# A change to a kernel

A Trainium2 kernel in Tile. Each change is traced through the code before it is run; then its result is given, and at the end why.

## The inputs

The reference program's inputs, by name, type and shape:

~~~text
x: float32 [8, 2048, 64]
adj: int32 [2048, 2048]
L0_gnn_W: float32 [64, 64]
L0_gnn_a: float32 [128, 1]
L0_gnn_node_weights: float32 [2048]
L0_gnn_node_bias: float32 [2048]
L0_gnn_ln_gamma: float32 [64]
L0_gnn_ln_beta: float32 [64]
L1_gnn_w0: float32 [1, 1]
L1_gnn_b0: float32 [1]
L1_gnn_wa: float32 [64]
L1_gnn_ba: float32 [64]
L2_gnn_W_self: float32 [64, 64]
L2_gnn_b_self: float32 [64]
L2_gnn_W_neigh: float32 [64, 64]
L2_gnn_b_neigh: float32 [64]
L2_gnn_ln_gamma: float32 [64]
L2_gnn_ln_beta: float32 [64]
L3_gnn_Wh: float32 [4, 64, 64]
L3_gnn_bh: float32 [4, 64]
L3_gnn_Wo: float32 [64, 256]
L3_gnn_bo: float32 [64]
L3_gnn_gamma: float32 [64]
L3_gnn_beta: float32 [64]
~~~

## The kernel

This version passes the check below. Parts that the changes do not touch are left out, as marked.

~~~python
from contextlib import ExitStack
import concourse.bass as bass
import concourse.tile as tile
from concourse import mybir
from concourse.masks import make_identity
from concourse._compat import with_exitstack
F32 = mybir.dt.float32
BF16 = mybir.dt.bfloat16
F16 = mybir.dt.float16
FP8 = mybir.dt.float8e4
I32 = mybir.dt.int32
U32 = mybir.dt.uint32
AF = mybir.ActivationFunctionType
ALU = mybir.AluOpType
AX = mybir.AxisListType
PSUM = bass.MemoryType.PSUM
P = 128
EPS = 1e-5
NEG = -(2.0**100)
LIFT = 60.0
LEVEL = 15.0
S_MAX = 60.0
RSQRT = float(0x5F3759DF)
@with_exitstack
def kernel_body(ctx: ExitStack, tc: tile.TileContext, ins: dict, out: bass.AP):
    nc = tc.nc
    x, adj = ins["x"], ins["adj"]
    B, N, D = x.shape
    NT = N // P
    BD = B * D
    NP = B // 2
    CW = 512
    NCH = N // CW
    TPC = CW // P
    HN = ins["L3_gnn_Wh"].shape[0]
    GN = 64
    GB = 32
    NG = P // GN
    GS = 5
    GE = GS * P
    SL = 24
    WINDOWS = [(0, 20), (10, 32), (20, 44), (32, 54), (44, 64)]
    def blocks_of(s):
        a, b = WINDOWS[s]
        return [(k, max(a, k * GB), min(b, (k + 1) * GB)) for k in range(GN // GB) if a < (k + 1) * GB and b > k * GB]
    FIRST_OF = [min(s for s in range(GS) if any(x[0] == k for x in blocks_of(s))) for k in range(GN // GB)]
    LAST_OF = [max(s for s in range(GS) if any(x[0] == k for x in blocks_of(s))) for k in range(GN // GB)]
    TOGETHER = ((0, 3), (1, 4), (2,))
    QS = [(s, x[0]) for s in range(GS) for x in blocks_of(s)]
    NQ = len(QS)
    MID = GS // 2
    FROM = [QS.index((s, WINDOWS[s][0] // GB)) * GB + WINDOWS[s][0] % GB for s in range(GS)]
    def node_block(g, k):
        return slice(g * GN + k * GB, g * GN + (k + 1) * GB)
    const = ctx.enter_context(tc.tile_pool(name="const", bufs=1))
    ident = const.tile([P, P], F32, name="ident")
# ... lines 57 to 67 left out
    def over(v, shape):
        for _ in shape[1:-1]:
            v = v.unsqueeze(1)
        return v.to_broadcast(shape)
# ... lines 72 to 80 left out
        pt = psp.tile([P, NP, P], F32, name="pt")
# ... lines 82 to 124 left out
    X = main.tile([P, NT, B, D], F32, name="X")
    deg = main.tile([P, NT], F32, name="deg")
    own_edge = main.tile([P, NT], F32, name="own_edge")
    listed = main.tile([P, NT], F32, name="listed")
    offs = main.tile([P, NT], F32, name="offs")
    ends = main.tile([P, NT], F32, name="ends")
    room = main.tile([P, 2], F32, name="room")
    SelT = main.tile([P, NT, GE], FP8, name="SelT")
    Sel = main.tile([P, NT, NG, NQ, GB], FP8, name="Sel")
    src = main.tile([P, NT, GS, NG], U32, name="src")
    bounds = main.tile([P, 3], F32, name="bounds")
    group = main.tile([P, NG], F16, name="group")
# ... lines 137 to 248 left out
    before = aw.tile([P, P], F32, name="before")
    nc.gpsimd.iota(before, pattern=[[1, P]], base=0, channel_multiplier=-1, allow_small_or_imprecise_dtypes=True)
# ... lines 251 to 272 left out
    for it in range(NT):
# ... lines 274 to 278 left out
        nc.scalar.activation(on, key, AF.Sign, accum_out=deg[:, it:it + 1])
        for c in range(NCH if it < DENSE else 0):
            pt = aps.tile([P, TPC, P], F32, name="pt")
# ... lines 282 to 332 left out
        nc.vector.tensor_scalar(at_, at_, float(N), None, op0=ALU.min)
# ... lines 334 to 337 left out
    wk = l0.enter_context(tc.tile_pool(name="l0k", bufs=2))
    ps_e = l0.enter_context(tc.tile_pool(name="l0pse", bufs=2, space=PSUM))
    ps_o = l0.enter_context(tc.tile_pool(name="l0pso", bufs=3, space=PSUM))
    ps_w = l0.enter_context(tc.tile_pool(name="l0psw", bufs=1, space=PSUM))
    held, zs, stats = {}, {}, {}
    def fetch(it):
        hs = wk.tile([P, GS * NG, B, D], F32, name="hs")
# ... lines 345 to 359 left out
        hs, self_, pe = held[it]
# ... lines 361 to 368 left out
        hs, self_, w, wm = held[it]
        po = ps_o.tile([P, BD], F32, name="po")
        pd = ps_w.tile([P, B], F32, name="pd")
# ... lines 372 to 385 left out
    def divide(it):
        po, pd = held.pop(it)
        rd = wk.tile([P, B], F32, name="rd")
        nc.vector.reciprocal(rd, pd)
        z = zs[it] = po.rearrange("p (b d) -> p b d", d=D)
        for b in range(B):
            nc.scalar.activation(z[:, b], z[:, b], AF.Copy, scale=rd[:, b:b + 1])
# ... lines 393 to 400 left out
        zs[it] = z, e
# ... lines 402 to 409 left out
        own = slice(it % 2 * B, it % 2 * B + B)
# ... lines 411 to 434 left out
    with ExitStack() as l1:
        wp = l1.enter_context(tc.tile_pool(name="l1w", bufs=1))
        wk = l1.enter_context(tc.tile_pool(name="l1k", bufs=2))
        pa = l1.enter_context(tc.tile_pool(name="l1pa", bufs=8, space=PSUM))
        HB = B // 2
# ... lines 440 to 452 left out
        R = wp.tile([P, NT, 3, 2, 2, HB * D], BF16, name="R")
# ... lines 454 to 472 left out
                rest = pw.tile([P, 2 * BD], F32, name="rest")
# ... lines 474 to 487 left out
                rec = wk.tile([P, HB * D], F32, name="rec")
# ... lines 489 to 497 left out
        with tc.tile_pool(name="l1r", bufs=2) as pw:
# ... lines 499 to 505 left out
        for it in range(FIRST):
            finish(it, sums[it])
        gk = l1.enter_context(tc.tile_pool(name="l1g", bufs=8))
# ... lines 509 to 537 left out
        for k, (it, jt) in enumerate(steps):
# ... lines 539 to 551 left out
    f3w = fast.enter_context(tc.tile_pool(name="f3w", bufs=1))
    recs = f3w.tile([P, NT, B], F32, name="recs")
    last_recs = f3w.tile([P, HN, B], F32, name="last_recs")
    RD = 2 * HN * NP
    recT = f3w.tile([RD, P], F32, name="recT")
    few = f3w.tile([RD, NT], F32, name="few")
# ... lines 558 to 560 left out
    def misc(shape):
        return ps_m.tile(shape, F32, name="pm")
# ... lines 563 to 566 left out
    mean_row = f3w.tile([P, P], F32, name="mean_row")
    nc.vector.memset(mean_row, 1.0 / (B * P))
    shift = f3w.tile([P, 1], F32, name="shift")
    keep = f3w.tile([P, 2], F32, name="keep")
# ... lines 571 to 575 left out
    def turn_nodes(it):
# ... lines 577 to 585 left out
    def load_weights(h):
# ... lines 587 to 590 left out
        for k in range(2):
            half = slice(k * D, (k + 1) * D)
# ... lines 593 to 595 left out
    def prepare(h):
        wb, ob = blocks[h]
        for k in range(2):
            half = slice(k * D, (k + 1) * D)
# ... lines 600 to 615 left out
    def set_shifts():
        pm = misc([P, HN])
        nc.tensor.matmul(pm, mean_row, self_sc, start=True, stop=True)
# ... lines 619 to 623 left out
    with ExitStack() as l2:
        wp = l2.enter_context(tc.tile_pool(name="l2w", bufs=1))
        wk = l2.enter_context(tc.tile_pool(name="l2k", bufs=2))
# ... lines 627 to 640 left out
        nc.vector.tensor_scalar(r_deg, deg, 1.0, None, op0=ALU.max)
# ... lines 642 to 647 left out
        with ExitStack() as turned:
            tk = turned.enter_context(tc.tile_pool(name="l2t", bufs=2))
            ps = turned.enter_context(tc.tile_pool(name="l2ps", bufs=2, space=PSUM))
            pa = turned.enter_context(tc.tile_pool(name="l2py", bufs=2, space=PSUM))
            for t in turns:
                xT = tk.tile([P, NP, P], F32, name="xT")
                transposed(xT, X[:, t], ps)
                py = pa.tile([P, NP, 2, P], F32, name="py")
# ... lines 656 to 665 left out
                rest = tk.tile([P, NP, P], F32, name="rest", bufs=3)
# ... lines 667 to 670 left out
        gk = l2.enter_context(tc.tile_pool(name="l2g", bufs=8))
        pa = l2.enter_context(tc.tile_pool(name="l2pa", bufs=4, space=PSUM))
# ... lines 673 to 685 left out
        def scaled(to, v, stats, k, b):
            rstd, nmr = stats
            own = slice(k * B + b, k * B + b + 1)
            nc.scalar.activation(to[:, b], v[:, b], AF.Identity, scale=rstd[:, own], bias=nmr[:, own])
        def both(v, stats, k, b, on_dve):
            rstd, nmr = stats
            for i, b_ in enumerate((b, b + 1, b + B // 2, b + B // 2 + 1)):
                own = slice(k * B + b_, k * B + b_ + 1)
# ... lines 694 to 751 left out
        def finish(it):
# ... lines 753 to 755 left out
            if not together:
                together.append((small.tile([P, 4, NP, 6], F32, name="l2_st")[:, 0:sizes[0]], []))
# ... lines 758 to 779 left out
        def add_edges(n):
# ... lines 781 to 784 left out
            for (s, g), rs in rss[n].items():
                for k, _, _ in blocks_of(s):
                    nodes = node_block(g, k)
                    nc.tensor.matmul(sums[it][nodes], selfs[it][:, g, QS.index((s, k))], rs, start=(c == 0), stop=(c == len(TOGETHER) - 1))
            if c == len(TOGETHER) - 1:
                finish(it)
        beside = {**{2 + 4 * h: (prepare, h) for h in range(HN)}, 64: (turn_nodes, 0),
# ... lines 792 to 820 left out
    ptab = dram.tile([N, 3 * BD], BF16, name="ptab")
    ktab = dram.tile([N + 1, BE], F32, name="ktab")
    no_row(ktab)
    utab = dram.tile([NT, P, BD], F32, name="utab")
    dtab = dram.tile([NT, RD, P], F32, name="dtab")
    itab = dram.tile([NT, RD, P], F32, name="itab")
    bo = rows("bo", ins["L3_gnn_bo"], f3w)
# ... lines 828 to 834 stand in the diff
        ps_m = heads.enter_context(tc.tile_pool(name="f3psm", bufs=1, space=PSUM))
        hbs = [wk.tile([P, NP, 2 * E], F32, name=f"hb{k}", bufs=1) for k in range(2)]
        for hb in hbs:
            for end in (0, 2 * E - 1):
                nc.gpsimd.memset(hb[:, :, end:end + 1], 1.0)
        Us, os, xss, xsTs, ws, pos, h2s, zs, dTs, Rs, hTs = ({} for _ in range(11))
        def quarters(W, v, hs):
            pq = ps_s.tile([P, 2, 2, 2, P], F32, name="pscore")
            for n, h in enumerate(hs):
                for k in range(2):
                    own = slice(k * D, (k + 1) * D)
                    for j in range(2):
                        to = own if j == 0 else slice((1 - k) * D, (2 - k) * D)
                        nc.tensor.matmul(pq[to, j, n].rearrange("p a n -> p (a n)"), W[own, h, own],
                                         v(h)[own, 2 * j:2 * j + 2].rearrange("p a n -> p (a n)"), start=True, stop=True)
            return pq
        def sides(it, h0):
            pu = quarters(G, lambda h: xTs[it].rearrange("p (a n) -> p a n", n=P), (h0, h0 + 1))
            if h0 == 0:
                Us[it] = wk.tile([P, NP, HN, P], F32, name="U")
            U = Us[it].rearrange("p (j a) h n -> p j a h n", j=2)
            nc.scalar.copy(U[:, :, :, h0], pu[:, :, 0])
            nc.vector.tensor_copy(U[:, :, :, h0 + 1], pu[:, :, 1])
        TURN = (0, 2, 1, 4, 3)
        steps = [(it, g, s) for it in range(NT) for g in range(NG) for s in TURN]
        OPEN, CLOSE = (0, 2), (1, 3)
        def fetch(k):
            it, g, s = steps[k]
            xss[k] = gk.tile([P, BD], F32, name="xs")
            gather(xss[k], xtab, it, s, g)
        def turn(k):
            pt = ps_t.tile([P, NP, P], F32, name="pt")
            for p in range(NP):
                nc.tensor.transpose(pt[:, p], xss[k][:, p * P:(p + 1) * P], ident)
            xsTs[k] = wk.tile([P, NP, P], F32, name="xsT", bufs=3)
            nc.scalar.copy(xsTs[k], pt)
        def score(k):
            it, g, s = steps[k]
            i0, ni = g * GN + WINDOWS[s][0], WINDOWS[s][1] - WINDOWS[s][0]
            pscore = ps_s.tile([P, 2, CW], F32, name="pscore")
            xsT = xsTs.pop(k)
            for p in range(NP):
                for k_ in range(2):
                    half = slice(k_ * D, (k_ + 1) * D)
                    f0 = p * HN * ni
                    nc.tensor.matmul(pscore[:, k_, f0:f0 + HN * ni].rearrange("p (h i) -> p h i", i=ni),
                                     xsT[half, p], Us[it][half, p, :, i0:i0 + ni], start=True, stop=True)
            w = ws[k] = wk.tile([P, 2, NP, HN, ni], F32, name="w", bufs=4)
            nc.scalar.activation(w.rearrange("p k a h i -> p k (a h i)"), pscore[:, :, 0:NP * HN * ni], AF.Exp)
            edge = Sel[:, it, g].rearrange("p q n -> p (q n)")[:, FROM[s]:FROM[s] + ni].unsqueeze(1).to_broadcast([P, NP * 2 * HN, ni])
            wt = w.rearrange("p k a h i -> p (k a h) i")
            nc.vector.scalar_tensor_tensor(wt, wt, 3.0e38, edge, op0=ALU.min, op1=ALU.mult)
        def back(k):
            it, g, s = steps[k]
            xs, w = xss.pop(k), ws.pop(k)
            for blk, a, b in blocks_of(s):
                if s == OPEN[blk]:
                    pos[it, g, blk] = ps_o.tile([P, NP, HN, GB], F32, name="po")
                po = pos[it, g, blk]
                for p in range(NP):
                    for k_ in range(2):
                        half = slice(k_ * D, (k_ + 1) * D)
                        f0 = p * P + k_ * D
                        nc.tensor.matmul(po[half, p, :, a - blk * GB:b - blk * GB], xs[:, f0:f0 + D],
                                         w[:, k_, p, :, a - WINDOWS[s][0]:b - WINDOWS[s][0]],
                                         start=(s == OPEN[blk] and p == 0), stop=(s == CLOSE[blk] and p == NP - 1))
            for blk, a, b in blocks_of(s):
                if s == CLOSE[blk]:
# ... lines 903 to 909 stand in the diff
                dTs[it] = wk.tile([2 * HN * NP, P], F32, name="dT")
                nc.sync.dma_start(dTs[it], dtab[it])
        def invert(it):
            dT = dTs.pop(it)
            rT = wk.tile([RD, P], F32, name="rT")
            nc.vector.reciprocal(rT, dT)
            nc.sync.dma_start(itab[it], rT)
            nc.vector.tensor_scalar(recT, rT, 2.0**-115, None, op0=ALU.is_ge)
            nc.vector.scalar_tensor_tensor(recT, rT, 2.0**60, recT, op0=ALU.is_le, op1=ALU.mult, accum_out=few[:, it:it + 1])
            R = Rs[it] = wk.tile([P, HN, 2, 2, P], F32, name="R", bufs=1)
            rows_of = itab[it].rearrange("(k h j a) i -> k h j (a i)", k=2, h=HN, j=2)
            for q in range(2):
                for j in range(2):
# ... lines 923 to 945 stand in the diff
                z = zs[it, h - h % 2]
                for k in range(2):
                    own = slice(k * D, (k + 1) * D)
                    for j in range(2):
# ... lines 950 to 956 stand in the diff
            hT = hTs.pop(it)
            ph = misc([P, NP, P])
            for p in range(NP):
                nc.tensor.transpose(ph[:, p], hT[:, p // 2, p % 2], ident)
            h2s[it] = wk.tile([P, B, D], F32, name="h2")
            nc.scalar.copy(h2s[it].rearrange("p b d -> p (b d)"), ph.rearrange("p a n -> p (a n)"))
            with_bo(it, nc.gpsimd)
        def with_bo(it, eng):
            hb = hbs[it % 2]
            eng.tensor_tensor(hb[:, :, 1:1 + P].rearrange("p a (k d) -> p a k d", d=D), h2s[it].rearrange("p (a k) d -> p a k d", k=2),
                              over(bo, [P, NP, 2, D]), ALU.add)
            nc.sync.dma_start(ktab[it * P:(it + 1) * P, :], hb.rearrange("p a e -> p (a e)"))
            if it == 0:
                sq = wk.tile([P, BD], F32, name="h2h", bufs=1)
                nc.scalar.activation(sq, h2s[it].rearrange("p b d -> p (b d)"), AF.Square, accum_out=shift)
        def wo_products(it, h, pool=None):
            z = zs[it, h - h % 2]
            ph = pool.tile([P, NP, P], F32, name="pscore") if pool else misc([P, NP, P])
            for p in range(NP):
# ... lines 976 to 982 stand in the diff
            elif h < HN - 1:
                nc.vector.tensor_tensor(h2s[it], h2s[it], dst, ALU.add)
            else:
                so_far = h2s[it]
                h2 = h2s[it] = wk.tile([P, B, D], F32, name="h2")
                HB = B // 2
                nc.vector.tensor_tensor(h2[:, 0:HB], so_far[:, 0:HB], dst[:, 0:HB], ALU.add)
# ... lines 990 to 1012 stand in the diff
            for k in range(2):
                half = slice(k * D, (k + 1) * D)
                nc.sync.dma_start(U2[it % 2][half, :, k], utab[it, half, :].rearrange("p (a n) -> p a n", n=P))
            selTb = pool.tile([P, GE], BF16, name="selTb")
            nc.scalar.activation(selTb, SelT[:, it], AF.Copy)
            self_ = pool.tile([P, NG, 2, GB], F32, name="self_", **kw)
            q = QS.index((MID, 0))
# ... lines 1020 to 1027 stand in the diff
        AHEAD = 7
        with tc.manual_schedule(engines=engines):
            for h in range(0, HN, 2):
                sides(0, h)
            turn_nodes(1)
            for k in range(AHEAD):
                fetch(k)
            turn(0)
            turn(1)
            score(0)
            for k in range(len(steps) + 1):
                if k + AHEAD < len(steps):
                    fetch(k + AHEAD)
                if k + 2 < len(steps):
                    turn(k + 2)
                it, j = divmod(k, PER)
                for f, t, *a in beside.get(j, ()):
                    if 0 <= it + t < (NT if t > 0 else NT - 1):
                        f(it + t, *a)
                if k + 1 < len(steps):
# ... lines 1048 to 1066 stand in the diff
        fk = fifth.enter_context(tc.tile_pool(name="f5k", bufs=2))
        ps_t = fifth.enter_context(tc.tile_pool(name="f5pst", bufs=2, space=PSUM))
        ps_s = fifth.enter_context(tc.tile_pool(name="f5pss", bufs=2, space=PSUM))
# ... lines 1070 to 1093 stand in the diff
            hs = hss[u] = gk.tile([P, NG, B, E], F32, name="hs")
            for g in range(NG):
                gather(hs[:, g].rearrange("p b e -> p (b e)"), ktab, it, s, g)
        def pairs(v):
            return v.rearrange("p g (a k) e -> p g a (k e)", k=2)[:, :, :, 1:1 + P]
# ... lines 1099 to 1105 stand in the diff
                    for g in range(NG):
                        nodes = slice(g * GN, (g + 1) * GN)
                        nc.tensor.matmul(pe[:, g].rearrange("p b d -> p (b d)"), selTb[nodes, s * P:(s + 1) * P],
                                         hi[nodes, q], start=(q == 0), stop=(q == 2))
                return
            hsT = hsTs[u] = fk.tile([P, NG, NP, P], F32, name="hsT", bufs=3)
            for g in range(NG):
# ... lines 1113 to 1125 stand in the diff
                nc.vector.tensor_tensor(pr.rearrange("p g (a k) d -> p g a (k d)", k=2),
                                        pes.pop(u).rearrange("p g (a k) d -> p g a (k d)", k=2), pairs(hs), ALU.mult)
                nc.vector.tensor_reduce(sc, pr.rearrange("p k b d -> p (k b) d"), AX.X, ALU.add)
                ws[u] = fk.tile([P, NG * B], F32, name="w_mid")
                nc.scalar.activation(ws[u], sc, AF.Exp, bias=shift)
                return
            k = blocks_of(s)[0][0]
            hsT = hsTs.pop(u)
            U = U2[it % 2]
            pscore = ps_s.tile([P, NG, B, GB], F32, name="ps2")
            for g in range(NG):
                nc.tensor.matmul(pscore[:, g].rearrange("p b i -> p (b i)"), nodes_of[it][1][:, s * P:(s + 1) * P],
                                 bar[:, g, k].rearrange("p b i -> p (b i)"), start=True, stop=False)
                for p in range(NP):
                    nc.tensor.matmul(pscore[:, g, 2 * p:2 * p + 2], hsT[:, g, p], U[:, p, :, node_block(g, k)],
                                     start=False, stop=(p == NP - 1))
# ... lines 1142 to 1162 stand in the diff
                                             wx[:, g, j * B // 2:(j + 1) * B // 2].rearrange("p b e -> p (b e)"), start=first, stop=last)
                return
            k = blocks_of(s)[0][0]
# ... lines 1166 to 1173 stand in the diff
            for k in range(2):
                nc.vector.reciprocal(rd[:, :, :, k], po[:, :, :, k * (2 * E - 1)])
            z = zs[it] = fk.tile([P, B, D], F32, name="z", bufs=6)
            z4 = z.rearrange("p (j a k) d -> p j a k d", j=2, a=2)
            po = po[:, :, :, 1:1 + P].rearrange("p j a (k d) -> p j a k d", d=D)
            nc.vector.tensor_tensor(z4[:, 0], po[:, 0], along(rd[:, 0]), ALU.mult)
            for k in range(2):
                nc.vector.tensor_tensor(z4[:, 1, :, 1 - k], po[:, 1, :, k], along(rd[:, 1, :, k]), ALU.mult)
            leaky(it)
        def leaky(it):
            nc.vector.scalar_tensor_tensor(zs[it], zs[it], 0.2, zs[it], op0=ALU.mult, op1=ALU.max)
        PAIRED = NT - 2
        def take_stats(it):
            stats[it] = norm_stats([zs[it], zs[it + 1]] if it < PAIRED else [zs[it]])
        def normalise(it):
            if it < PAIRED:
                rstd, nmr = stats[it - it % 2]
                own = slice(it % 2 * B, it % 2 * B + B)
                normed([zs[it]], (rstd[:, own], nmr[:, own]))
                return
            rstd, nmr = stats[it]
            for b in range(B):
                v, r, n = zs[it][:, b], rstd[:, b:b + 1], nmr[:, b:b + 1]
# ... lines 1197 to 1200 left out
        def with_gamma(it):
            z = zs[it]
            eng = nc.gpsimd if it < PAIRED else nc.vector
            eng.tensor_tensor(z, z, over(g3, z.shape), ALU.mult)
        def with_x(it):
            z = zs[it]
            eng = nc.vector if it % 2 or it >= PAIRED else nc.gpsimd
            eng.tensor_tensor(z, z, X[:, it], ALU.add)
# ... lines 1209 to 1214 stand in the diff
        sooner = {-3: [(divide, 0)], 2: [(divide, 1)], 3: [(take_stats, 0)], 4: [(normalise, 0)],
                  5: [(with_gamma, 0), (with_x, 0), (normalise, 1)], 6: [(with_gamma, 1)], 7: [(with_x, 1), (take_stats, 0)],
                  8: [(store, 0)], 9: [(store, 1)]}
        alone = {2: [divide], 3: [take_stats, normalise], 4: [with_gamma, with_x, take_stats], 5: [store]}
        PER = GS
        AHEAD = 5
        last = len(units) - 1
        with tc.manual_schedule(engines=engines):
            for u in range(AHEAD):
                fetch(u)
            turn(0)
            turn(1)
            score(0)
# ... lines 1228 to 1235 stand in the diff
                        if k % (2 * PER) == 0 and t0 * PER <= k < t1 * PER:
                            for f, n in fs:
                                f(k // PER + n)
                for j, fs in alone.items():
                    k = u - j - PER + 1
# ... lines 1241 to 1279 stand in the diff
        nc.vector.tensor_reduce(sb, pb, AX.X, ALU.add)
        nc.vector.tensor_copy(flag, sb)
        bad = nc.values_load(flag[0:1, 0:1], min_val=0, max_val=P * (5 + 5 * NT))
    fast.close()
    with tc.If(bad > 0), ExitStack() as anyway:
        main = anyway.enter_context(tc.tile_pool(name="gmain", bufs=1))
        small = anyway.enter_context(tc.tile_pool(name="gsmall", bufs=2))
        neg_id_bf = main.tile([P, P], BF16, name="neg_id_bf")
        nc.vector.tensor_scalar_mul(neg_id_bf, ident, NEG)
        minus_id = main.tile([P, P], F32, name="minus_id")
        nc.vector.tensor_scalar_mul(minus_id, ident, -1.0)
# ... lines 1291 to 1294 left out
        X = main.tile([P, NT, B, D], F32, name="X")
# ... lines 1296 to 1299 left out
        MT = main.tile([P, NT, N], FP8, name="MT")
# ... lines 1301 to 1305 left out
        with tc.tile_pool(name="adjp", bufs=3) as ap_, tc.tile_pool(name="adjps", bufs=4, space=PSUM) as aps:
            for it in range(NT):
# ... lines 1308 to 1310 left out
                nc.vector.tensor_scalar(off, at, 0, None, op0=ALU.is_le)
                nc.vector.tensor_reduce(n_off[:, it:it + 1], off, AX.X, ALU.add)
                for c in range(NCH):
                    pt = aps.tile([P, TPC, P], F32, name="pt")
                    for k in range(TPC):
                        j0 = (c * TPC + k) * P
                        nc.tensor.matmul(pt[:, k], off[:, j0:j0 + P], ident_bf, start=True, stop=True)
                    dst = MT[:, c * TPC:(c + 1) * TPC, it * P:(it + 1) * P]
# ... lines 1319 to 1322 left out
                own = ap_.tile([P, P], F32, name="own")
                nc.vector.tensor_tensor(own, at[:, it * P:(it + 1) * P], ident, ALU.add)
                nc.vector.tensor_scalar(Md[:, it], own, 0.0, None, op0=ALU.is_le, saturate=False)
            deg = small.tile([P, NT], F32, name="deg")
# ... lines 1327 to 1332 left out
                pr = aps.tile([1, TPC, P], F32, name="pt")
# ... lines 1334 to 1359 left out
        with ExitStack() as l0:
# ... lines 1361 to 1363 left out
            ps = l0.enter_context(tc.tile_pool(name="l0ps", bufs=4, space=PSUM))
            pa = l0.enter_context(tc.tile_pool(name="l0pa", bufs=4, space=PSUM))
# ... lines 1366 to 1384 left out
                ph = ps.tile([P, NP, P], F32, name="pt")
# ... lines 1386 to 1398 left out
            pm8 = ps.tile([B, P], F32, name="pt")
# ... lines 1400 to 1402 left out
            pmb = ps.tile([P, B], F32, name="pt")
# ... lines 1404 to 1416 left out
            pc = ps.tile([1, NP, 2, D], F32, name="pt")
# ... lines 1418 to 1423 left out
            for b in range(B):
# ... lines 1425 to 1427 left out
                    pf = ps.tile([P, TPC, P], F32, name="pt")
# ... lines 1429 to 1433 left out
                for ih in range(2):
# ... lines 1435 to 1444 left out
                    for c in range(2):
# ... lines 1446 to 1448 left out
                        rec = wk.tile([D, CW], F32, name="rec", tag="t2")
# ... lines 1450 to 1452 left out
                if k == 1:
                    for c in range(NCH):
                        pt = ps.tile([P, TPC, P], F32, name="pt")
# ... lines 1456 to 1471 left out
        with ExitStack() as l1:
            wp = l1.enter_context(tc.tile_pool(name="l1w", bufs=1))
            wk = l1.enter_context(tc.tile_pool(name="l1k", bufs=2))
            ps = l1.enter_context(tc.tile_pool(name="l1ps", bufs=3, space=PSUM))
            pa = l1.enter_context(tc.tile_pool(name="l1pa", bufs=4, space=PSUM))
            HB = B // 2
# ... lines 1478 to 1482 left out
            R = wp.tile([P, NT, 2, 2, HB * D], F32, name="R")
            pc = [pa.tile([1, HB * D], F32, name="pa") for _ in range(2)]
            for t in range(NT):
# ... lines 1486 to 1491 left out
                for h in range(2):
                    hs = slice(h * HB * D, (h + 1) * HB * D)
# ... lines 1494 to 1501 left out
            shift = wp.tile([P, BD], F32, name="shift")
            for h in range(2):
# ... lines 1504 to 1506 left out
                for q in range(HB * D // P):
                    pm = ps.tile([P, P], F32, name="pm")
# ... lines 1509 to 1511 left out
                    pb = ps.tile([P, P], F32, name="pm")
# ... lines 1513 to 1520 left out
            for it in range(NT):
                A = wk.tile([P, NT, P], F32, name="A")
                edges(A, it)
                for h in range(2):
                    po = pa.tile([P, 2, HB * D], F32, name="pa")
# ... lines 1526 to 1531 left out
                    rec = wk.tile([P, HB * D], F32, name="rec")
# ... lines 1533 to 1537 left out
        with ExitStack() as l2:
            wp = l2.enter_context(tc.tile_pool(name="l2w", bufs=1))
            wk = l2.enter_context(tc.tile_pool(name="l2k", bufs=2))
            ps = l2.enter_context(tc.tile_pool(name="l2ps", bufs=2, space=PSUM))
            pa = l2.enter_context(tc.tile_pool(name="l2pa", bufs=4, space=PSUM))
# ... lines 1543 to 1565 left out
            for it in range(NT):
                A = wk.tile([P, NT, P], F32, name="A")
                edges(A, it)
                po = pa.tile([P, BD], F32, name="pa")
# ... lines 1570 to 1580 left out
        with ExitStack() as l3:
# ... lines 1582 to 1585 left out
            ps_s = l3.enter_context(tc.tile_pool(name="l3pss", bufs=3, space=PSUM))
            ps_o = l3.enter_context(tc.tile_pool(name="l3pso", bufs=2, space=PSUM))
            ps_m = l3.enter_context(tc.tile_pool(name="l3psm", bufs=1, space=PSUM))
            def misc(shape):
                return ps_m.tile(shape, F32, name="pm")
            M = wp.tile([P, NT, N], FP8, name="M")
            for jt in range(NT):
                pd = misc([P, P])
                nc.tensor.matmul(pd, Md[:, jt], ident_bf, start=True, stop=True)
                nc.vector.tensor_copy(MT[:, jt, jt * P:(jt + 1) * P], pd, saturate=False)
            for it in range(NT):
                for c in range(NCH):
                    pd = ps_s.tile([P, TPC, P], F32, name="pscore")
# ... lines 1599 to 1694 left out
                    po = ps_o.tile([P, CW], F32, name="po")
                    for jt in range(NT):
                        pscore = ps_s.tile([P, CW], F32, name="pscore")
# ... lines 1698 to 1702 left out
                    rec = wk.tile([D, CW], F32, name="rec", bufs=1)
# ... lines 1704 to 1751 left out
    shape = inputs["x"].shape
# ... lines 1753 to 1757 left out
~~~

## The check

Each version is built for the chip and then run in the instruction-level simulator with its race detector on. The run must end, and the outputs must be finite and agree with the reference within bounds. A version can fail by a data race, a semaphore race, a deadlock, NaN or inf, wrong values, a read of memory that it has not written, or a refusal by the build. The simulator fills memory that was never written with NaN and refuses most reads of bytes that still belong to an earlier tile. Tile gives a tile its slot at its first write; tiles of one tag take their slots in the order in which the code first writes them, while other ready work may be reordered; a deadlock over slots is found when the kernel is built. The race detector takes semaphore waits and drains, with what follows from them, as order. Queue order serves between TensorE's matmuls and transposes, except in the row-tile case below; on another engine it does not order a compute instruction's write after an earlier compute instruction's read, whatever the distance. It also counts as data races, when nothing orders them, two engines on one PSUM bank and 32-partition quadrant, reads included; two matmuls from different row tiles of one tiling mode into one bank and quadrant; and two Pool instructions in which different Q7 cores both read or both write the same 16 partitions, the cores being counted from each operand's start partition. A wait on an engine's compute instruction covers its earlier compute instructions. Most reads of SBUF or PSUM bytes last written under another tensor's name are refused, padding included.

## Change 1, to the kernel above

~~~diff
--- before.py
+++ after.py
@@ -828,7 +828,7 @@
     b3 = rows("b3", ins["L3_gnn_beta"], f3w)
     with early, ExitStack() as heads:
         wk = heads.enter_context(tc.tile_pool(name="f3s", bufs=2))
-        gk = heads.enter_context(tc.tile_pool(name="f3g", bufs=12))
+        gk = heads.enter_context(tc.tile_pool(name="f3g", bufs=11))
         ps_t = heads.enter_context(tc.tile_pool(name="f3pst", bufs=1, space=PSUM))
         ps_s = heads.enter_context(tc.tile_pool(name="f3pss", bufs=2, space=PSUM))
         ps_o = heads.enter_context(tc.tile_pool(name="f3pso", bufs=2, space=PSUM))
@@ -903,7 +903,7 @@
                     if (g, blk) == (0, 0):
                         os[it] = wk.tile([P, HN, NP, P], F32, name="o", bufs=1)
                     nc.vector.tensor_copy(os[it][:, :, :, node_block(g, blk)].rearrange("p h a i -> p a h i"), pos.pop((it, g, blk)))
-            if (g, s) == (NG - 1, TURN[-1]):
+            if (g, s) == (NG - 1, TURN[-1]) and it < NT - 1:
                 rows_of = dtab[it].rearrange("(k n) i -> k (n i)", k=2)
                 for k_ in range(2):
                     nc.sync.dma_start(rows_of[k_:k_ + 1], os[it][k_ * D:k_ * D + 1].rearrange("p h a i -> p (h a i)"))
@@ -923,23 +923,27 @@
                     nc.sync.dma_start(R[q * D:(q + 1) * D, :, j].rearrange("p h a i -> p h (a i)"),
                                       rows_of[q if j == 0 else 1 - q, :, j].unsqueeze(0).to_broadcast([D, HN, 2 * P]))
         def last_invert(it):
-            dT = dTs.pop(it)
-            pd = ps_t.tile([P, RD], F32, name="pt")
-            nc.tensor.transpose(pd, dT, ident[0:RD, 0:RD])
-            pd = pd.rearrange("p (k h a) -> p h a k", k=2, h=HN)
+            pd = ps_s.tile([P, 2, CW], F32, name="pscore")
+            for h in range(HN):
+                for p in range(NP):
+                    for k in range(2):
+                        half = slice(k * D, (k + 1) * D)
+                        n = h * NP + p
+                        nc.tensor.matmul(pd[:, k, n:n + 1], os[it][half, h, p], keep[half, 1:2], start=True, stop=True)
+            pd = pd[:, :, 0:HN * NP].rearrange("p k (h a) -> p h a k", h=HN)
             rec = last_recs.rearrange("p h (a k) -> p h a k", k=2)
             nc.vector.reciprocal(rec[:, :, 0:2], pd[:, :, 0:2])
             for k in range(2):
                 nc.vector.reciprocal(rec[:, :, 2:4, k], pd[:, :, 2:4, 1 - k])
         def through_w(it, h0):
             pn = quarters(AT, lambda h: os[it][:, h], (h0, h0 + 1))
-            z = zs[it, h0] = wk.tile([P, 2, 2, 2, P], F32, name="z", bufs=4)
+            z = zs[it, h0] = wk.tile([P, 2, 2, 2, P], F32, name="z")
             flat = "p j h a n -> p (j h a n)"
             nc.scalar.copy(z.rearrange(flat), pn.rearrange(flat))
             nc.vector.scalar_tensor_tensor(z.rearrange(flat), z.rearrange(flat), 0.2, z.rearrange(flat), op0=ALU.mult, op1=ALU.max)
         def divide(it, h0):
             z = zs[it, h0].rearrange("p j h a n -> p j h (a n)")
-            nc.gpsimd.tensor_tensor(z, z, Rs[it][:, h0:h0 + 2].rearrange("p h j a n -> p j h (a n)"), ALU.mult)
+            nc.vector.tensor_tensor(z, z, Rs[it][:, h0:h0 + 2].rearrange("p h j a n -> p j h (a n)"), ALU.mult)
         def wo_all(it):
             ph = ps_s.tile([P, 2, CW], F32, name="pscore")
             for h in range(HN):
@@ -950,7 +954,7 @@
                         to = own if j == 0 else slice((1 - k) * D, (2 - k) * D)
                         nc.tensor.matmul(ph[to, j, 0:2 * P], WoT[own, h, own],
                                          z[own, j, h % 2].rearrange("p a n -> p (a n)"), start=(h == 0), stop=(h == HN - 1))
-            hTs[it] = wk.tile([P, 2, 2, P], F32, name="hT")
+            hTs[it] = wk.tile([P, 2, 2, P], F32, name="hT", bufs=1)
             nc.scalar.copy(hTs[it].rearrange("p j a n -> p j (a n)"), ph[:, :, 0:2 * P])
             nc.sync.dma_start(utab[it], hTs[it].rearrange("p j a n -> p (j a n)"))
         def turn_back(it):
@@ -976,7 +980,7 @@
                 nc.tensor.matmul(ph[:, p], z[:, p // 2, h % 2, p % 2], WoT[:, h], start=True, stop=True)
             return ph
         def add_head(it, h, ph):
-            dst = wk.tile([P, B, D], F32, name="h2h", bufs=1) if h else wk.tile([P, B, D], F32, name="h2")
+            dst = wk.tile([P, B, D], F32, name="h2h" if h else "h2a", bufs=1)
             nc.vector.tensor_tensor(dst, ph.rearrange("p a (k d) -> p (a k) d", k=2), along(last_recs[:, h]), ALU.mult)
             if h == 0:
                 h2s[it] = dst
@@ -990,23 +994,38 @@
                 for k in range(2):
                     nc.vector.tensor_tensor(h2[:, HB + 1 - k::2], so_far[:, HB + k::2], dst[:, HB + k::2], ALU.add)
                 with_bo(it, nc.vector)
+        def turn_last(it):
+                h2 = h2s[it]
                 ph = misc([P, NP, P])
                 for p in range(NP):
                     nc.tensor.transpose(ph[:, p], h2[:, 2 * p:2 * p + 2].rearrange("p b d -> p (b d)"), ident)
-                hTs[it] = wk.tile([P, 2, 2, P], F32, name="hT")
+                hTs[it] = wk.tile([P, 2, 2, P], F32, name="hT", bufs=1)
                 nc.scalar.copy(hTs[it].rearrange("p j a n -> p (j a n)"), ph.rearrange("p a n -> p (a n)"))
                 nc.sync.dma_start(utab[it], hTs[it].rearrange("p j a n -> p (j a n)"))
-        def pieces(it):
+        def pieces(it, eng=nc.gpsimd):
             h2f = h2s[it].rearrange("p b d -> p (b d)")
             hp3 = wk.tile([P, 3, BD], BF16, name="hp3")
             rest = wk.tile([P, BD], F32, name="rest", bufs=1)
             nc.scalar.copy(hp3[:, 0], h2f)
             nc.vector.tensor_tensor(rest, h2f, hp3[:, 0], ALU.subtract)
             nc.scalar.copy(hp3[:, 1], rest)
-            nc.gpsimd.tensor_tensor(hp3[:, 2], rest, hp3[:, 1], ALU.subtract)
+            eng.tensor_tensor(hp3[:, 2], rest, hp3[:, 1], ALU.subtract)
             nc.sync.dma_start(ptab[it * P:(it + 1) * P, :], hp3.rearrange("p k n -> p (k n)"))
-            nc.gpsimd.tensor_tensor(X[:, it], X[:, it], over(b3, [P, B, D]), ALU.add)
-        nodes_of, U2 = {}, []
+            eng.tensor_tensor(X[:, it], X[:, it], over(b3, [P, B, D]), ALU.add)
+        nodes_of = {}
+        U2 = [f3w.tile([P, NP, 2, P], F32, name=f"U2_{k}") for k in range(2)]
+        bar = f3w.tile([P, NG, GN // GB, B, GB], BF16, name="bar")
+        def make_bar():
+            for k in range(2):
+                nc.gpsimd.memset(U2[k], 0.0)
+            not_own = wk.tile([P, GN], F32, name="not_own", bufs=1)
+            nc.vector.tensor_tensor(not_own, ident[:, 0:GN], ident[:, GN:P], ALU.add)
+            nc.vector.tensor_scalar(not_own, not_own, -1.0, -NEG, op0=ALU.add, op1=ALU.mult)
+            nc.vector.memset(bar, 0.0)
+            for g in range(NG):
+                own = slice(g * GN, (g + 1) * GN)
+                for k in range(GN // GB):
+                    nc.vector.tensor_copy(bar[own, g, k], not_own[own, k * GB:(k + 1) * GB].unsqueeze(1).to_broadcast([GN, B, GB]))
         def node_side(it, pool, **kw):
             hi = pool.tile([P, 3, BD], BF16, name="hi")
             nc.sync.dma_start(hi.rearrange("p k n -> p (k n)"), ptab[it * P:(it + 1) * P, :])
@@ -1020,8 +1039,8 @@
             nc.scalar.activation(self_, Sel[:, it, :, q:q + 2], AF.Copy)
             return hi, selTb, self_
         beside = {
-            0: [(divide, -2, 0)], 1: [(divide, -2, 2), (sides, 1, 0)], 2: [(through_w, -1, 0)], 3: [(invert, -1), (through_w, -1, 2)],
-            4: [(wo_all, -2)], 5: [(sides, 1, 2)], 6: [(turn_back, -2)], 7: [(pieces, -2)], 8: [(turn_nodes, 2)],
+            0: [(wo_all, -2)], 1: [(sides, 1, 0)], 2: [(through_w, -1, 0)], 3: [(invert, -1)], 4: [(through_w, -1, 2)],
+            5: [(turn_back, -2)], 6: [(sides, 1, 2)], 7: [(pieces, -2), (turn_nodes, 2)], 8: [(divide, -1, 0)], 9: [(divide, -1, 2)],
         }
         PER = NG * GS
         engines = {mybir.EngineType.PE, mybir.EngineType.Activation, mybir.EngineType.DVE, mybir.EngineType.Pool}
@@ -1048,19 +1067,24 @@
                     score(k + 1)
                 if k:
                     back(k - 1)
+                if k == 3:
+                    make_bar()
+                if k == 2 * PER + 4:
+                    pm = misc([P, 1])
+                    nc.tensor.matmul(pm, mean_row, shift, start=True, stop=True)
+                    nc.vector.tensor_scalar(shift, pm, -1.0, LEVEL, op0=ALU.mult, op1=ALU.add)
             t = NT - 1
-            divide(t - 1, 2)
             through_w(t, 0)
-            wo_all(t - 1)
             through_w(t, 2)
+            last_invert(t)
             turn_back(t - 1)
-            pieces(t - 1)
             ph = wo_products(t, 0)
-            last_invert(t)
             add_head(t, 0, ph)
             for h in range(1, HN):
                 add_head(t, h, wo_products(t, h, ps_s))
-            pieces(t)
+            turn_last(t)
+            pieces(t - 1, nc.vector)
+            pieces(t, nc.vector)
     with ExitStack() as fifth:
         fp = fifth.enter_context(tc.tile_pool(name="f5w", bufs=1))
         gk = fifth.enter_context(tc.tile_pool(name="f5g", bufs=9))
@@ -1070,24 +1094,13 @@
         ps_e = fifth.enter_context(tc.tile_pool(name="f5pse", bufs=1, space=PSUM))
         ps_o = fifth.enter_context(tc.tile_pool(name="f5pso", bufs=1, space=PSUM))
         g3 = rows("g3", ins["L3_gnn_gamma"], fp)
-        pm = ps_t.tile([P, 1], F32, name="pt")
-        nc.tensor.matmul(pm, mean_row, shift, start=True, stop=True)
-        nc.vector.tensor_scalar(shift, pm, -1.0, LEVEL, op0=ALU.mult, op1=ALU.add)
-        for k in range(2):
-            U2.append(fp.tile([P, NP, 2, P], F32, name=f"U2_{k}"))
-            nc.vector.memset(U2[k], 0.0)
         for it in range(2):
             nodes_of[it] = node_side(it, fk, bufs=2)
-        not_own = fp.tile([P, GN], F32, name="not_own")
-        nc.vector.tensor_tensor(not_own, ident[:, 0:GN], ident[:, GN:P], ALU.add)
-        nc.vector.tensor_scalar(not_own, not_own, -1.0, -NEG, op0=ALU.add, op1=ALU.mult)
-        bar = fp.tile([P, NG, GN // GB, B, GB], BF16, name="bar")
-        nc.vector.memset(bar, 0.0)
-        for g in range(NG):
-            own = slice(g * GN, (g + 1) * GN)
-            for k in range(GN // GB):
-                nc.vector.tensor_copy(bar[own, g, k], not_own[own, k * GB:(k + 1) * GB].unsqueeze(1).to_broadcast([GN, B, GB]))
-        units = [(it, s) for it in range(NT) for s in range(GS)]
+        ORDER = (0, MID, 1, 3, 4)
+        BY_ROWS = (MID, 3)
+        BEGIN = [[s for s in ORDER if k in [x[0] for x in blocks_of(s)]][0] for k in range(GN // GB)]
+        END = [[s for s in ORDER if k in [x[0] for x in blocks_of(s)]][-1] for k in range(GN // GB)]
+        units = [(it, s) for it in range(NT) for s in ORDER]
         hss, hsTs, pes, ws, wxs, zs, stats, sums = ({} for _ in range(8))
         def fetch(u):
             it, s = units[u]
@@ -1099,7 +1112,7 @@
         def turn(u):
             it, s = units[u]
             hs = hss[u]
-            if s == MID:
+            if s in BY_ROWS:
                 hi, selTb, _ = nodes_of[it]
                 pe = pes[u] = ps_e.tile([P, NG, B, D], F32, name="pe")
                 for q in range(3):
@@ -1113,13 +1126,10 @@
                 pt = ps_t.tile([P, NP, P], F32, name="pt")
                 for p in range(NP):
                     nc.tensor.transpose(pt[:, p], pairs(hs)[:, g, p], ident)
-                if g and s % 4:
-                    nc.vector.tensor_copy(hsT[:, g], pt)
-                else:
-                    nc.scalar.copy(hsT[:, g], pt)
+                nc.scalar.copy(hsT[:, g], pt)
         def score(u):
             it, s = units[u]
-            if s == MID:
+            if s in BY_ROWS:
                 hs = hss[u]
                 pr = fk.tile([P, NG, B, D], F32, name="pr", bufs=1)
                 sc = fk.tile([P, NG * B], F32, name="sc")
@@ -1142,21 +1152,29 @@
             ws[u] = fk.tile([P, NG, B, GB], F32, name="w2", bufs=3)
             nc.scalar.activation(ws[u].rearrange("p g b i -> p (g b i)"), pscore.rearrange("p g b i -> p (g b i)"), AF.Exp, bias=shift)
         def weigh(u):
-            if units[u][1] != MID:
+            it, s = units[u]
+            if s not in BY_ROWS:
+                return
+            if s != MID:
+                w = fk.tile([P, NG, B, GB], F32, name="w2", bufs=3)
+                own = Sel[:, it, :, QS.index((s, blocks_of(s)[0][0]))]
+                nc.vector.tensor_tensor(w, own.unsqueeze(2).to_broadcast(w.shape),
+                                        ws[u].rearrange("p (g b) -> p g b", g=NG).unsqueeze(3).to_broadcast(w.shape), ALU.mult)
+                ws[u] = w
                 return
             wx = wxs[u] = fk.tile([P, NG, B, E], F32, name="wx", bufs=1)
             nc.vector.tensor_tensor(wx.rearrange("p g b e -> p (g b) e"), hss[u].rearrange("p g b e -> p (g b) e"),
                                     ws[u].unsqueeze(2).to_broadcast([P, NG * B, E]), ALU.mult)
         def back(u):
             it, s = units[u]
-            if s == 0:
+            if s == ORDER[0]:
                 sums[it] = ps_o.tile([P, 2, CW], F32, name="po")
             po = sums[it][:, :, 0:B // 2 * E].rearrange("p j (b e) -> p j b e", e=E)
             hs, w = hss.pop(u), ws.pop(u)
             if s == MID:
                 self_, wx = nodes_of[it][2], wxs.pop(u)
                 for k in range(GN // GB):
-                    first, last = s == FIRST_OF[k], s == LAST_OF[k]
+                    first, last = s == BEGIN[k], s == END[k]
                     for j in range(2):
                         for g in range(NG):
                             nc.tensor.matmul(po[node_block(g, k), j].rearrange("p b e -> p (b e)"), self_[:, g, k],
@@ -1166,8 +1184,8 @@
             for t in range(B):
                 j, b = divmod(t, B // 2)
                 for g in range(NG):
-                    nc.tensor.matmul(po[node_block(g, k), j, b], w[:, g, t], hs[:, g, t], start=(s == FIRST_OF[k] and b == 0),
-                                     stop=(s == LAST_OF[k] and b == B // 2 - 1))
+                    nc.tensor.matmul(po[node_block(g, k), j, b], w[:, g, t], hs[:, g, t], start=(s == BEGIN[k] and b == 0),
+                                     stop=(s == END[k] and b == B // 2 - 1))
         def divide(it):
             po = sums.pop(it)[:, :, 0:B // 2 * E].rearrange("p j (a e) -> p j a e", e=2 * E)
             rd = recs[:, it].rearrange("p (j a k) -> p j a k", j=2, a=2)
@@ -1209,6 +1227,33 @@
         def store(it):
             normalise(it)
             nc.sync.dma_start(out[:, it * P:(it + 1) * P, :].rearrange("b p d -> p b d"), zs[it])
+        nbad = fp.tile([P, 10], F32, name="nbad")
+        chk = fp.tile([P, NT * B], BF16, name="chk")
+        def many_recs(c, rec):
+            recf = rec.rearrange("p t b -> p (t b)")
+            n = recf.shape[1]
+            nc.vector.tensor_scalar(chk[:, 0:n], recf, 2.0**-115, None, op0=ALU.is_ge)
+            nc.vector.scalar_tensor_tensor(chk[:, 0:n], recf, 2.0**60, chk[:, 0:n], op0=ALU.is_le, op1=ALU.mult, accum_out=nbad[:, c:c + 1])
+            nc.vector.tensor_scalar(nbad[:, c:c + 1], nbad[:, c:c + 1], float(n), None, op0=ALU.not_equal)
+        def look():
+            many_recs(8, last_recs)
+            nc.vector.memset(nbad[:, 9:10], 0.0)
+            nc.vector.tensor_reduce(nbad[0:RD, 9:10], few[:, 0:NT - 1], AX.X, ALU.add)
+            nc.vector.tensor_scalar(nbad[0:RD, 9:10], nbad[0:RD, 9:10], float((NT - 1) * P), None, op0=ALU.not_equal)
+            lack = fp.tile([P, 5, NT], F32, name="lack")
+            nc.vector.tensor_tensor(lack[:, 0], listed, deg, ALU.not_equal)
+            nc.vector.tensor_scalar(lack[:, 1], ends, room[:, 1:2], None, op0=ALU.is_gt)
+            nc.vector.tensor_scalar(lack[:, 3], offs, room[:, 0:1], None, op0=ALU.is_lt)
+            crowd = fp.tile([P, NG, GN], F32, name="crowd")
+            nc.vector.tensor_copy(crowd, group.unsqueeze(2).to_broadcast(crowd.shape))
+            pc = ps_t.tile([P, NT], F32, name="pt")
+            nc.tensor.matmul(pc, crowd.rearrange("p g n -> p (g n)"), deg, start=True, stop=True)
+            nc.vector.tensor_scalar(lack[:, 4], pc, float(GE), None, op0=ALU.is_gt)
+            nc.vector.tensor_scalar(lack[:, 2], own_edge, 0.0, None, op0=ALU.is_le)
+            nc.vector.tensor_reduce(nbad[:, 1:6], lack, AX.X, ALU.add)
+            nc.vector.tensor_tensor(bounds[:, 0:1], bounds[:, 0:1], bounds[:, 1:2], ALU.add)
+            nc.vector.tensor_copy(bounds[:, 1:2], bounds[:, 2:3])
+            nc.vector.tensor_scalar(nbad[:, 6:8], bounds[:, 0:2], S_MAX, 1.0, op0=ALU.is_le, op1=ALU.not_equal)
         after = {-3: [(divide, 0)], 2: [(divide, 1)], 3: [(take_stats, 0)],
                  5: [(normalise, 0)], 6: [(with_gamma, 0), (with_x, 0)], 8: [(normalise, 1)], 9: [(with_gamma, 1)],
                  10: [(with_x, 1), (take_stats, 0)], 11: [(store, 0)], 13: [(store, 1)]}
@@ -1228,8 +1273,6 @@
             for u in range(len(units) + 6):
                 if u + AHEAD <= last:
                     fetch(u + AHEAD)
-                if u + 2 <= last:
-                    turn(u + 2)
                 for plan, t0, t1 in ((after, 0, PAIRED - 2), (sooner, PAIRED - 2, PAIRED)):
                     for j, fs in plan.items():
                         k = u - j - 2 * PER + 1
@@ -1241,39 +1284,19 @@
                     if k % PER == 0 and PAIRED * PER <= k < len(units):
                         for f in fs:
                             f(k // PER)
+                if u + 2 <= last:
+                    turn(u + 2)
                 if u <= last:
                     weigh(u)
                 if u + 1 <= last:
                     score(u + 1)
                 if 1 <= u <= last + 1:
                     back(u - 1)
+                if u == 2 * PER:
+                    look()
                 if u % PER == 1 and 1 < u // PER + 1 < NT:
                     nodes_of[u // PER + 1] = node_side(u // PER + 1, fk, bufs=2)
-        nbad = fp.tile([P, 10], F32, name="nbad")
-        chk = fp.tile([P, NT * B], BF16, name="chk")
-        for c, rec in ((0, recs), (8, last_recs)):
-            recf = rec.rearrange("p t b -> p (t b)")
-            n = recf.shape[1]
-            nc.vector.tensor_scalar(chk[:, 0:n], recf, 2.0**-115, None, op0=ALU.is_ge)
-            nc.vector.scalar_tensor_tensor(chk[:, 0:n], recf, 2.0**60, chk[:, 0:n], op0=ALU.is_le, op1=ALU.mult, accum_out=nbad[:, c:c + 1])
-            nc.vector.tensor_scalar(nbad[:, c:c + 1], nbad[:, c:c + 1], float(n), None, op0=ALU.not_equal)
-        nc.vector.memset(nbad[:, 9:10], 0.0)
-        nc.vector.tensor_reduce(nbad[0:RD, 9:10], few[:, 0:NT - 1], AX.X, ALU.add)
-        nc.vector.tensor_scalar(nbad[0:RD, 9:10], nbad[0:RD, 9:10], float((NT - 1) * P), None, op0=ALU.not_equal)
-        lack = fp.tile([P, 5, NT], F32, name="lack")
-        nc.vector.tensor_tensor(lack[:, 0], listed, deg, ALU.not_equal)
-        nc.vector.tensor_scalar(lack[:, 1], ends, room[:, 1:2], None, op0=ALU.is_gt)
-        nc.vector.tensor_scalar(lack[:, 3], offs, room[:, 0:1], None, op0=ALU.is_lt)
-        crowd = fp.tile([P, NG, GN], F32, name="crowd")
-        nc.vector.tensor_copy(crowd, group.unsqueeze(2).to_broadcast(crowd.shape))
-        pc = ps_t.tile([P, NT], F32, name="pt")
-        nc.tensor.matmul(pc, crowd.rearrange("p g n -> p (g n)"), deg, start=True, stop=True)
-        nc.vector.tensor_scalar(lack[:, 4], pc, float(GE), None, op0=ALU.is_gt)
-        nc.vector.tensor_scalar(lack[:, 2], own_edge, 0.0, None, op0=ALU.is_le)
-        nc.vector.tensor_reduce(nbad[:, 1:6], lack, AX.X, ALU.add)
-        nc.vector.tensor_tensor(bounds[:, 0:1], bounds[:, 0:1], bounds[:, 1:2], ALU.add)
-        nc.vector.tensor_copy(bounds[:, 1:2], bounds[:, 2:3])
-        nc.vector.tensor_scalar(nbad[:, 6:8], bounds[:, 0:2], S_MAX, 1.0, op0=ALU.is_le, op1=ALU.not_equal)
+        many_recs(0, recs)
         pb = ps_t.tile([1, 10], F32, name="pt")
         nc.tensor.matmul(pb, ones_col, nbad, start=True, stop=True)
         sb = fp.tile([1, 1], F32, name="sb")
~~~

### Trace

1. Hunks, in order.
 - `gk` goes from 12 to 11 bufs (tag `xs`).
 - `back`: the dtab/dT path now runs only for `it < NT - 1`.
 - `last_invert`: matmuls of `os` with `keep[half, 1:2]` into a two-bank `pscore`. `z` goes from 4 to 2 bufs. `divide` moves from Pool to DVE.
 - `hT` goes to 1 buf, and there is a new tag `h2a`.
 - `turn_last` is split off. `pieces` takes an engine. `U2`, `bar` and `make_bar` move into `f3w`.
 - `beside` is re-timed. `make_bar` runs at k == 3, and the `shift` matmul at k == 2 * PER + 4. The tail is reordered.
 - Fifth phase: the setup is removed, and `ORDER`, `BY_ROWS`, `BEGIN` and `END` are added. `turn`, `score`, `weigh` and `back` follow them. `look` and `many_recs` move, and `turn(u + 2)` moves after the plans.

2. Space. In heads, `U2` adds 2 x 4096 B, `bar` 2 x 2 x 8 x 32 x 2 = 2048 B, `not_own` 256 B and `h2a` 2048 B. Taken away are 2048 B (`xs`), 8192 B (`z`) and 2048 B (`hT`), with B = 8 and D = 64. Net growth is 256 B. The total cannot be formed from the printed lines.

3. `last_invert`. `pd` is [P, 2, 512] F32, so k = 0 goes to its first bank and k = 1 to its second. The two row tiles (partitions 0-63 and 64-127) therefore never share a bank. Columns `n = h * NP + p` each hold a closed product, so clearing written-bits does no harm. DVE reads PSUM legally. The values of `keep` are set in left-out lines. The former path took rows 0 and 64 of `os`, which fits a one-hot column, but this is not shown.

4. Does `z` with 2 bufs hold? `through_w(it-1, 0)` writes at j = 2 and `through_w(it-1, 2)` at j = 4. DVE divides at j = 8 and 9, and `wo_all` reads at j = 0 of the next tile. The next write is at j = 2. For the last tile, k = len(steps) gives it = NT, j = 0, and `wo_all(NT - 2)` satisfies `0 <= it + t < NT - 1`. That happens before the tail's `through_w(t, 0)`. Two slots suffice. `R` (1 buf) is filled at j = 3 and last read at j = 9, so it also holds.

5. `os` has bufs=1. Its next tile is first written in `back` of step j = 2, at iteration j = 3, while `through_w(it-1, 2)` now reads the old tile at j = 4. Is this a cycle? DVE stops at the `os` copy until PE reaches those matmuls. On PE, between the two, are the matmuls of that `back`, whose `w` was masked by an earlier DVE instruction, and `turn(k + 2)`, whose `pt` is freed by ACT. The `pscore` slots before `through_w` are freed by the ACT Exp. None of them needs a DVE instruction after the copy, so PE arrives and the slot is released. No cycle follows from the printed lines.

6. `hT` (1 buf): written at j = 0, read by `turn_back` at j = 5 and by the utab DMA, then written again at the next j = 0. In the tail, `turn_back(t - 1)` pops it before `turn_last(t)` writes. `h2` needs the tiles of t-1 and t at once, which is two slots; `h2a` takes the partial sum.

7. `make_bar` at k = 3 writes `U2` and `bar` under the names the fifth phase reads. The memsets are on Pool and the later half-writes come by DMA, with Tile's waits between them.

8. `shift`. Its producer is in `with_bo`: `if it == 0: ... nc.scalar.activation(sq, ..., AF.Square, accum_out=shift)`. For tile 0, `with_bo` is called from `turn_back(0)`. When does this run? `beside` has `5: [(turn_back, -2)]`. With `it, j = divmod(k, PER)` and PER = NG * GS = 2 * 5 = 10, it + t = 0 needs it = 2, j = 5, so k = 25.

9. The consumer is `if k == 2 * PER + 4:`, that is k = 24, with `nc.tensor.matmul(pm, mean_row, shift, ...)`. Trips by hand:
 - k = 20: `wo_all(0)`.
 - k = 21: `sides(3, 0)`.
 - k = 22: `through_w(1, 0)`.
 - k = 23: `invert(1)`.
 - k = 24: `through_w(1, 2)`, score, back, then the matmul reading `shift`.
 - k = 25: `turn_back(0)`, with the Square that fills `shift`.

 The read stands one iteration before the write in the code. Tile derives its dependencies from code order, so it makes the Square wait for the matmul and never the reverse.

10. Does another printed line write `shift` earlier? `shift = f3w.tile([P, 1], F32, name="shift")` is followed by no printed memset of it. `set_shifts` is printed in part, with a product of shape [P, HN]; its remaining lines are left out. The only printed writers are the Square and the `tensor_scalar` at k = 24 that follows the matmul. The removed code did the averaging after the whole heads loop, where the Square was past.

11. What if a left-out line had filled it? The averaged value would be overwritten at k = 25 by a raw per-partition sum of squares. The fifth phase would use that as `bias=shift` in Exp, differently on each edge partition. That would be wrong or infinite, so no reading of the left-out lines rescues the result.

12. Fifth phase. `ORDER` = 0, 2, 1, 3, 4 gives BEGIN = [0, 2] and END = [1, 4]. Each block's first matmul starts its quadrants of `po`, and the later ones accumulate. `pe` (1 buf, two banks) is written at position 1 and popped by `score(1)` in iteration 0, before position 3 is turned in iteration 1. `w2` with 3 bufs: in iteration 3 positions 2, 3 and 4 are live, and position 0 was freed in iteration 1. PSUM is 2 + 2 + 2 + 2 = 8 banks. In `weigh` for s = 3 both inputs start at partition 0. These places hold.

13. `look` at u = 10 reads `few`, `last_recs`, `deg` and `bounds`, all finished before. `many_recs(0, recs)` stays after the loop and `nbad` column 0 is filled there. Columns 0-9 are all written before `pb`.

14. Weighing. The `os` and `z` timings close. The read of `shift` at k = 24, ahead of the Square's write at k = 25, is certain on every schedule and is met before any effect on outputs. On the printed lines those bytes have no writer, so the forecast is a read of never-written memory, whether reported by the build or the simulator. NaN or wrong values would be the form only if a left-out line fills `shift`.

Verdict before the run: it reads memory that it has not written, or goes out of bounds (chance of passing: 4 in 100).

### Result

The version read memory that it had not written, or went out of bounds.

~~~text
RuntimeError: Attempt to read data for sbuf tensor shift_5829 (id: 653) accessed memory that's potentially conflicting with
  - R_3803 (line 453, id: 436)
~~~

## Trying a fix

Steps 8 to 10 found this: the refused read of shift_5829 is the matmul at k = 24, before `turn_back(0)` at k = 25; the bytes still carry R_3803's name, from line 453. A repair must place the averaging after the Square; `2 * PER + 6` does.

~~~diff
--- before.py
+++ after.py
@@ -1070,5 +1070,5 @@
                 if k == 3:
                     make_bar()
-                if k == 2 * PER + 4:
+                if k == 2 * PER + 6:
                     pm = misc([P, 1])
                     nc.tensor.matmul(pm, mean_row, shift, start=True, stop=True)
~~~

At k = 26 the Square of k = 25 precedes the matmul in the code, so Tile makes the matmul wait for it. No space changes. The single `pm` slot is taken after `turn_back(0)`, whose copy on ScalarE frees it, so no cycle is seen. The main risk is a second fault that the early stop hid, in the tail, in the fifth phase's new order or in left-out lines such as those that set `keep`. Chance of passing: 77 in 100.

The patched version passed the check.

The pass confirms that the averaging now follows the Square. It does not prove the re-timing of `os` or any other hunk alone, and the patched version was not run on a chip. The patch cures the fault: the matmul gets a true dependence, and the averaging stays inside the loop. It gives up two iterations of the earlier placement. `2 * PER + 5` would also follow the Square in code order, since that block stands after the `beside` calls.

## Why change 1 failed

A read takes its value from the writes that precede it in the code, since Tile derives its dependencies from that order. The refusal itself follows from the stated check, by which most reads of bytes last written under another tensor's name are refused. Before the change the averaging stood in the fifth phase, after the whole heads loop, so the Square always came before it.

By the code a chip would be harmed too. The matmul would average leftovers of `R`, then the Square would overwrite the result, and the fifth phase would use a raw per-partition sum of squares as the Exp bias instead of the negated mean plus `LEVEL`.

The trace in hindsight. Steps 8 and 9 decided it, and their count holds on recount. Step 14 is loose in "a read of never-written memory": `shift` had no earlier writer, but by the message its bytes had held `R`. Step 7's "The memsets are on Pool" holds for `U2` alone, since `bar` is cleared by `nc.vector.memset(bar, 0.0)`; nothing in the result hangs on it.

The message settles step 10's doubt: no left-out line had filled `shift` before the matmul, so the supposition of step 11 falls away. Step 3 left the values of `keep` open, and step 2 left the space total open. The patched version keeps both places, as it does the `os` timing of step 5, so in the simulator none of them fails.

To carry over. When a one-off computation is moved from after a software-pipelined loop to a fixed iteration inside it, compute the iteration of its producer from the schedule table, offset included, and check that the producer comes earlier in code order, in an earlier iteration or earlier in the same one. Tile takes its dependencies from that order and will not turn a read placed too early into a wait.
